# A change to a kernel

A Trainium2 kernel in Tile for eight cores. Each change is traced through the code before it is run; then its result is given, and at the end why.

## The inputs

From the reference program:

~~~python
kernel_name = 'mk_sandwich_d2_jaxref_r4_a6207f'
~~~

The reference program's inputs, by name, type and shape, before any split over the cores:

~~~text
L0_attn_x: bfloat16 [2, 1024, 512]
L0_attn_Wq: bfloat16 [512, 512]
L0_attn_bq: bfloat16 [512]
L0_attn_Wkv: bfloat16 [512, 128]
L0_attn_bkv: bfloat16 [128]
L0_ffn_w1: bfloat16 [1408, 512]
L0_ffn_w2: bfloat16 [1408, 512]
L0_ffn_w3: bfloat16 [512, 1408]
L1_attn_q_w: bfloat16 [512, 512]
L1_attn_kv_w: bfloat16 [256, 512]
L1_attn_c_w: bfloat16 [512, 512]
L1_ffn_w_gate: bfloat16 [512, 2048]
L1_ffn_w_up: bfloat16 [512, 2048]
L1_ffn_w_down: bfloat16 [2048, 512]
~~~

## The kernel

This version passes the check below.

~~~python
import numpy as np
import ml_dtypes
from concourse import mybir
import concourse.bass as bass
BF = mybir.dt.bfloat16
F32 = mybir.dt.float32
I32 = mybir.dt.int32
ACT = mybir.ActivationFunctionType
ALU = mybir.AluOpType
AX = mybir.AxisListType
ALL8 = ("core_a", "core_b", "hbm")
GROUPS = [list(range(8))]
D = 512
NH0 = 1408
HS = NH0 // 8
NI = 2048
EPS = 1e-5
PIECES = ((0, 2), (2, 6), (6, 11))
def input_shard_spec():
    return {
        "L0_ffn_w1": (ALL8, None),
        "L0_ffn_w2": (ALL8, None),
        "L0_ffn_w3": (None, ALL8),
    }
def _tables():
    inv = 1.0 / (10000.0 ** (2.0 * np.arange(16, dtype=np.float32) / 32.0))
    rope = np.zeros((8, 128, 2, 256), np.float32)
    offs = np.zeros((8, 16), np.int32)
    msk = np.zeros((8, 128, 40), np.float32)
    d = np.arange(128) % 32 // 2
    for c in range(8):
        b, j = c // 4, 3 - c % 4
        pos = np.concatenate([np.arange(128) + 128 * j, np.arange(128) + 128 * (7 - j)]).astype(np.float32)
        ang = pos[None, :] * inv[d][:, None].astype(np.float32)
        rope[c, :, 0] = np.cos(ang)
        rope[c, :, 1] = np.sin(ang)
        for t in range(3):
            if j > t:
                core, half, qo = 4 * b + 3 - t, 0, 0
            else:
                core, half, qo = 4 * b + t - j, 1, 128
            offs[c, t] = core * 512 + half * 256
            offs[c, 8 + t] = qo
            msk[c, :, t] = 1.0 if j > t else 0.0
            msk[c, :, 4 + t] = 0.0 if j > t else 1.0
        offs[c, 12] = 4 * b
        for a in range(2):
            own = (j, 7 - j)[a]
            for i in range(8):
                kb = (3 - i % 4, 4 + i % 4)[i // 4]
                msk[c, :, 8 + 16 * a + 2 * i] = 1.0 if kb < own else 0.0
                msk[c, :, 9 + 16 * a + 2 * i] = 1.0 if kb == own else 0.0
    ident = np.eye(128, dtype=np.float32)
    tri = (np.arange(128)[:, None] <= np.arange(128)[None, :]).astype(np.float32)
    i = np.arange(32)
    sel = np.broadcast_to((i[None, None, :] % 4 == np.arange(4)[None, :, None]), (128, 4, 32)).reshape(128, 128)
    p = np.arange(128)
    spread = np.stack([(p[:, None] // 32 == p[None, :] // 32) & (p[:, None] % 32 == r) for r in range(4)], 1).reshape(128, 512)
    bf = ml_dtypes.bfloat16
    cst = np.concatenate([ident, tri, sel.astype(np.float32), spread.astype(np.float32), tri.T, (p[:, None] // 32 == np.arange(4)[None, :]).astype(np.float32)], 1)
    return rope.reshape(8, 128, 512).astype(bf), offs, msk, cst.astype(bf)
def kernel(tc, ins, outs):
    nc = tc.nc
    x, out = ins["L0_attn_x"], outs[0]
    rope_np, offs_np, msk_np, cst_np = _tables()
    rope_d = nc.inline_tensor(rope_np, name="ropetab")
    offs_d = nc.inline_tensor(offs_np, name="offstab")
    msk_d = nc.inline_tensor(msk_np, name="msktab")
    cst_d = nc.inline_tensor(cst_np, name="csttab")
    def after(inst, prereq):
        tc.add_manual_dep(inst.ins, prereq.ins.name,
                          mybir.DependencyInfo(mybir.DependencyClass.Sync, mybir.DependencyReason.DATA), reason="order")
    with tc.sbuf_pool(name="sb", bufs=1) as sb, tc.sbuf_pool(name="wk", bufs=2) as wk, \
         tc.psum_pool(name="pbig", bufs=2) as pbig, tc.psum_pool(name="pacc", bufs=2) as pacc:
        turn = [0]
        def acc(shape, dt=F32):
            turn[0] ^= 1
            return pacc.tile(shape, dt, name="acc" if turn[0] else "bcc")
        nc.scalar.preload_act_table_set("natural_log_exp_and_others")
        kvg = sb.tile([128, 8, 512], BF, name="kvg")
        ofull = [sb.tile([128, 8, n], BF, name=f"ofull{t}") for t, n in ((0, D), (1, D // 2), (2, D // 2))]
        gnorm = sb.tile([1, 8, 1], F32, name="gnorm")
        f0_cm = tc.sbuf_pool(name="f0", bufs=1)
        f0 = f0_cm.__enter__()
        e0_cm = tc.sbuf_pool(name="e0", bufs=1, side="right")
        e0 = e0_cm.__enter__()
        gall = f0.tile([8, 4], F32, name="gall")
        w12g = [f0.tile([128, 8, 8, 16 * (j1 - j0)], BF, name=f"w12g{i}") for i, (j0, j1) in enumerate(PIECES)]
        w3ga = f0.tile([128, 8, D], BF, name="w3ga")
        w3gb = f0.tile([128, 3, D], BF, name="w3gb")
        def bcast(cc, i, dst, src, pat, full, **sizes):
            inc = cc.remote_dma_broadcast_einops(dst, src, remote_sem=cc.sems[i], repeat=pat, sizes=sizes or None)
            cc.wait_inc(cc.sems[i], inc, acquire=[full])
        with tc.collective(replica_groups=GROUPS, shared_outs=[t[:] for t in (gall, *w12g, w3ga, w3gb)], sems=6) as cc:
            w1s = e0.tile([88, 2, D], BF, name="w1s")
            w2s = e0.tile([88, 2, D], BF, name="w2s")
            w3s = e0.tile([128, 4, HS], BF, name="w3s")
            nc.sync.dma_start(out=w1s[:], in_=ins["L0_ffn_w1"].rearrange("(s p) d -> p s d", p=88))
            nc.sync.dma_start(out=w2s[:], in_=ins["L0_ffn_w2"].rearrange("(s p) d -> p s d", p=88))
            nc.sync.dma_start(out=w3s[:], in_=ins["L0_ffn_w3"].rearrange("(o p) h -> p o h", p=128))
            pid = nc.sync.partition_id()
            b_ = pid // 4
            j_ = pid % 4
            xa = sb.tile([128, 2, D], BF, name="xa")
            nc.sync.dma_start(out=xa[:, 0, :], in_=x[bass.ds(b_, 1), bass.ds(384 - j_ * 128, 128), :].rearrange("a p d -> (a p) d"))
            nc.sync.dma_start(out=xa[:, 1, :], in_=x[bass.ds(b_, 1), bass.ds(512 + j_ * 128, 128), :].rearrange("a p d -> (a p) d"))
            cst = sb.tile([128, 1028], BF, name="cst")
            nc.sync.dma_start(out=cst[:], in_=cst_d[:, :])
            ident, tri, sel, spread, low, grp = cst[:, 0:128], cst[:, 128:256], cst[:, 256:384], cst[:, 384:896], cst[:, 896:1024], cst[:, 1024:1028]
            wkv = sb.tile([128, 4, 128], BF, name="wkv")
            nc.sync.dma_start(out=wkv[:], in_=ins["L0_attn_Wkv"].rearrange("(k p) c -> p k c", p=128))
            bkv = sb.tile([1, 128], BF, name="bkv")
            nc.sync.dma_start(out=bkv[:], in_=ins["L0_attn_bkv"][:].unsqueeze(0))
            ones_f = sb.tile([128, 128], F32, name="ones_f")
            nc.vector.memset(ones_f[:], 1.0)
            ones_b = sb.tile([128, 128], BF, name="ones_b")
            nc.vector.memset(ones_b[:], 1.0)
            nhalf = sb.tile([128, 1], F32, name="nhalf")
            nc.vector.memset(nhalf[:], -0.5)
            epst = sb.tile([128, 1], F32, name="epst")
            nc.vector.memset(epst[:], EPS)
            wu_ps = pbig.tile([128, 2, 512], F32, name="big")
            warm = sb.tile([128, 512], BF, name="warm")
            nc.vector.memset(warm[:], 0.0)
            for _ in range(8):
                nc.tensor.matmul(wu_ps[:, 0], lhsT=warm[:, 0:128], rhs=warm[:], start=True, stop=True)
            last = {}
            def switch_tables(name):
                last["table"] = nc.scalar.preload_act_table_set(name)
                after(last["table"], last["act"])
            def ln_coef(src, eps=EPS, on_act=False):
                st = wk.tile([128, 6], F32, name="st", bufs=4)
                mv = wk.tile([128, 2], F32, name="mv", bufs=8)
                ve = wk.tile([128, 1], F32, name="ve", bufs=4)
                rs = wk.tile([128, 1], F32, name="rs", bufs=8)
                nc.vector.bn_stats(st[:], src)
                nc.vector.bn_aggr(mv[:], st[:])
                if on_act:
                    nc.scalar.activation(out=ve[:], in_=mv[:, 1:2], func=ACT.Ln, bias=epst[:], scale=1.0)
                    last["act"] = nc.scalar.activation(out=rs[:], in_=ve[:], func=ACT.Exp, scale=-0.5)
                else:
                    nc.vector.tensor_scalar(out=ve[:], in0=mv[:, 1:2], scalar1=eps, scalar2=None, op0=ALU.add)
                    nc.gpsimd.tensor_tensor(out=rs[:], in0=ve[:], in1=nhalf[:], op=ALU.pow)
                return mv[:, 0:1], rs[:]
            def norm(dst, src, coef):
                nc.vector.tensor_scalar(out=dst, in0=src, scalar1=coef[0], scalar2=coef[1], op0=ALU.subtract, op1=ALU.mult)
            def transpose_to(dst, src, eng="v", nm=None):
                pt = pacc.tile([128, 4, 128], BF, name=nm) if nm else acc([128, 4, 128], BF)
                for k in range(4):
                    last["tp"] = nc.tensor.transpose(out=pt[:, k, :], in_=src[:, k * 128:(k + 1) * 128], identity=ident)
                if eng == "v":
                    nc.vector.tensor_copy(dst, pt[:])
                else:
                    last["act"] = nc.scalar.copy(out=dst, in_=pt[:])
            def add_ln(y, xprev, xnew, eps, on_act=True):
                m, rs = ln_coef(y, eps)
                xs = wk.tile([128, D], F32, name="xs")
                nc.vector.scalar_tensor_tensor(out=xs[:], in0=y, scalar=rs, in1=xprev, op0=ALU.mult, op1=ALU.add)
                xn = wk.tile([128, D], BF, name="xn")
                norm(xn[:], xs[:], ln_coef(xs[:]))
                c = wk.tile([128, 1], F32, name="c")
                nc.vector.scalar_tensor_tensor(out=c[:], in0=m, scalar=-1.0, in1=rs, op0=ALU.mult, op1=ALU.mult)
                if on_act:
                    nc.scalar.activation(out=xnew, in_=xs[:], func=ACT.Identity, bias=c[:], scale=1.0)
                else:
                    nc.vector.tensor_scalar(out=xnew, in0=xs[:], scalar1=c[:], scalar2=None, op0=ALU.add)
                return xn
            ps = sb.tile([128, 3], F32, name="ps")
            nc.vector.memset(ps[:], 0.0)
            junk = e0.tile([128, 2, D], BF, name="junk")
            nc.scalar.activation(out=junk[0:88], in_=w1s[:], func=ACT.Abs, accum_out=ps[0:88, 0:1])
            nc.vector.tensor_reduce(out=ps[0:88, 1:2], in_=w2s[:], axis=AX.XY, op=ALU.add, apply_absolute_value=True)
            nc.scalar.activation(out=junk[:].rearrange("p a b -> p (a b)")[:, 0:4 * HS], in_=w3s[:].rearrange("p o h -> p (o h)"), func=ACT.Abs, accum_out=ps[:, 2:3])
            gp = acc([1, 4])
            nc.tensor.matmul(gp[:, 0:3], lhsT=ones_f[:, 0:1], rhs=ps[:], start=True, stop=True)
            gs = sb.tile([1, 4], F32, name="gs")
            nc.scalar.copy(out=gs[:, 0:3], in_=gp[:, 0:3])
            bcast(cc, 0, gall[:, 0:3], gs[:, 0:3], "R p f -> S (R p) f", gall[:])
            scale_sent = cc.last_trigger
            qws = f0.tile([128, 4, D], BF, name="qws")
            after(nc.sync.dma_start(out=qws[:], in_=ins["L1_attn_q_w"].rearrange("(o p) d -> p o d", p=128)), scale_sent)
            kvws = f0.tile([128, 2, D], BF, name="kvws")
            after(nc.sync.dma_start(out=kvws[:], in_=ins["L1_attn_kv_w"].rearrange("(o p) d -> p o d", p=128)), scale_sent)
            msk = sb.tile([128, 40], F32, name="msk")
            after(nc.sync.dma_start(out=msk[:], in_=msk_d[bass.ds(pid, 1), :, :].rearrange("a p f -> (a p) f")), scale_sent)
            rope = sb.tile([128, 2, 256], BF, name="rope")
            after(nc.sync.dma_start(out=rope[:], in_=rope_d[bass.ds(pid, 1), :, :].rearrange("a p (s f) -> (a p) s f", s=2)), scale_sent)
            x1 = sb.tile([128, 2, D], F32, name="x1")
            xn1T = sb.tile([128, 4, 256], BF, name="xn1T")
            wv = wkv[:].rearrange("p k (g two d) -> p k g two d", g=4, two=2)
            bv = bkv[:].rearrange("o (g two d) -> o g two d", g=4, two=2)
            xns = [wk.tile([128, D], BF, name="xn") for t in range(2)]
            for t in range(2):
                norm(xns[t][:], xa[:, t, :], ln_coef(xa[:, t, :], on_act=True))
            w12r = e0.tile([128, 2, 4, HS], BF, name="w12r")
            pw = pbig.tile([128, 2, 512], F32, name="big")
            pwv = pw[:].bitcast(BF)
            for wi, ws in ((0, w1s), (1, w2s)):
                for k in range(4):
                    for s in range(2):
                        nc.tensor.transpose(out=pwv[:, wi, k * HS + s * 88:k * HS + (s + 1) * 88], in_=ws[:, s, k * 128:(k + 1) * 128], identity=ident[0:88, 0:88])
                nc.scalar.copy(out=w12r[:, wi].rearrange("p k h -> p (k h)"), in_=pwv[:, wi, 0:4 * HS])
            thp = pw[:, 0, 500:504]
            nc.tensor.matmul(thp[:, 0:3], lhsT=ones_f[0:8, :], rhs=gall[:, 0:3], start=True, stop=True)
            th = sb.tile([128, 3], F32, name="th")
            nth = sb.tile([128, 3], F32, name="nth")
            n_el = float(NH0 * D)
            nc.vector.tensor_scalar(out=th[:], in0=thp[:, 0:3], scalar1=0.5 / n_el, scalar2=0.5e-8, op0=ALU.mult, op1=ALU.add)
            nc.vector.tensor_scalar(out=nth[:], in0=thp[:, 0:3], scalar1=-0.5 / n_el, scalar2=-0.5e-8, op0=ALU.mult, op1=ALU.add)
            vps = []
            for t in range(2):
                xnT = wk.tile([128, 4, 128], BF, name="xnT")
                transpose_to(xnT[:], xns[t][:])
                vp = acc([128, 64])
                for k in range(4):
                    nc.tensor.matmul(vp[:], lhsT=xnT[:, k, :], rhs=wv[:, k, :, 1, :], start=(k == 0), stop=False)
                nc.tensor.matmul(vp[:], lhsT=ones_b[0:1, :], rhs=bv[:, :, 1, :], start=False, stop=True)
                vps.append(vp)
            w3ra = e0.tile([128, D], BF, name="w3ra")
            w3rb = e0.tile([48, D], BF, name="w3rb")
            pw = pbig.tile([128, 2, 512], F32, name="big")
            pwv = pw[:].bitcast(BF)
            for o in range(4):
                nc.tensor.transpose(out=pwv[:, 0, o * 128:(o + 1) * 128], in_=w3s[:, o, 0:128], identity=ident)
                nc.tensor.transpose(out=pwv[0:48, 1, o * 128:(o + 1) * 128], in_=w3s[:, o, 128:HS], identity=ident)
            nc.scalar.copy(out=w3ra[:], in_=pwv[:, 0, 0:512])
            nc.scalar.copy(out=w3rb[:], in_=pwv[0:48, 1, 0:512])
            def ternary(dst, src, wi, tmp):
                p = src.shape[0]
                nc.vector.tensor_scalar(out=tmp, in0=src, scalar1=nth[0:p, wi:wi + 1], scalar2=None, op0=ALU.is_lt)
                nc.vector.tensor_scalar(out=dst, in0=src, scalar1=th[0:p, wi:wi + 1], scalar2=None, op0=ALU.is_gt)
                nc.vector.tensor_tensor(out=dst, in0=dst, in1=tmp, op=ALU.subtract)
            jpairs = [(0, 1), (2, 3), (4, 5), (6, 7), (8, 9), (10,)]
            def gather(js):
                i = next(i for i, p in enumerate(PIECES) if p[0] <= js[0] < p[1])
                res = []
                for j in js:
                    jj = j - PIECES[i][0]
                    wj = f0.tile([128, 8, 8, 16], BF, name="wj", bufs=5)
                    nc.vector.tensor_copy(wj[:].rearrange("p w r q -> p r w q"), w12g[i][:, :, :, jj * 16:(jj + 1) * 16])
                    res.append(wj)
                return res
            def send_piece(i):
                j0, j1 = PIECES[i]
                n = 16 * (j1 - j0)
                q = e0.tile([128, 2, 4, n], BF, name=f"w12q{i}")
                tmp = e0.tile([128, 2, 4, n], BF, name=f"w12t{i}")
                for wi in range(2):
                    ternary(q[:, wi], w12r[:, wi, :, j0 * 16:j1 * 16], wi, tmp[:, wi])
                bcast(cc, 1 + i, w12g[i][:].rearrange("p r w f -> p r (w f)"), q[:].rearrange("p w k f -> p (w k f)"), "R p f -> S p R f", w12g[i][:])
            send_piece(0)
            filler = acc([128, 512])
            for _ in range(15):
                nc.tensor.matmul(filler[:], lhsT=warm[:, 0:128], rhs=warm[:], start=True, stop=True)
            for t in range(2):
                vn = wk.tile([128, 4, 1, 16], F32, name="vn")
                norm(vn[:].rearrange("p g o d -> p (g o d)"), vps[t][:], ln_coef(vps[t][:], on_act=True))
                nc.vector.tensor_tensor(out=x1[:, t, :].rearrange("p (g h d) -> p g h d", g=4, h=8),
                                        in0=xa[:, t, :].rearrange("p (g h d) -> p g h d", g=4, h=8),
                                        in1=vn[:].to_broadcast([128, 4, 8, 16]), op=ALU.add)
            for t in range(2):
                xn = wk.tile([128, D], BF, name="xn")
                m, rs = ln_coef(x1[:, t, :], on_act=True)
                nb = wk.tile([128, 1], F32, name="nb")
                nc.vector.scalar_tensor_tensor(out=nb[:], in0=m, scalar=-1.0, in1=rs, op0=ALU.mult, op1=ALU.mult)
                last["act"] = nc.scalar.activation(out=xn[:], in_=x1[:, t, :], func=ACT.Identity, bias=nb[:], scale=rs)
                transpose_to(xn1T[:, :, t * 128:(t + 1) * 128], xn[:], "s")
                if t == 0:
                    filler = acc([128, 4, 128])
                    for _ in range(6):
                        nc.tensor.matmul(filler[:], lhsT=warm[:, 0:128], rhs=xn1T[:, :, 0:128], start=True, stop=True)
            send_piece(1)
            wj0 = gather(jpairs[0])
            send_piece(2)
            w3qa = e0.tile([128, D], BF, name="w3qa")
            w3qb = e0.tile([48, D], BF, name="w3qb")
            w3ta = e0.tile([128, D], BF, name="w3ta")
            w3tb = e0.tile([48, D], BF, name="w3tb")
            ternary(w3qa[:], w3ra[:], 2, w3ta[:])
            ternary(w3qb[:], w3rb[:], 2, w3tb[:])
            bcast(cc, 4, w3ga[:], w3qa[:], "R (j q) o -> S (R q) j o", w3ga[:], j=8, q=16)
            bcast(cc, 5, w3gb[:], w3qb[:], "R (j q) o -> S (R q) j o", w3gb[:], j=3, q=16)
            w3_sent = cc.last_trigger
        with tc.collective(replica_groups=GROUPS, shared_outs=[t[:] for t in (kvg, gnorm, *ofull)], sems=5) as cc:
            qwT = sb.tile([128, 4, D], BF, name="qwT")
            qwR = sb.tile([128, 4, D], BF, name="qwR")
            kvT = sb.tile([128, 4, 256], BF, name="kvT")
            kwR = sb.tile([128, 4, 128], BF, name="kwR")
            cwT = sb.tile([128, 4, D], BF, name="cwT")
            def rotated(dst, src):
                d2 = dst.rearrange("p k (c two) -> p k c two", two=2)
                s2 = src.rearrange("p k (c two) -> p k c two", two=2)
                nc.scalar.mul(out=d2[:, :, :, 0], in_=s2[:, :, :, 1], mul=-1.0)
                nc.scalar.copy(out=d2[:, :, :, 1], in_=s2[:, :, :, 0])
            def prep_kv(k):
                pt = acc([128, 2, 128], BF)
                for o in range(2):
                    nc.tensor.transpose(out=pt[:, o, :], in_=kvws[:, o, k * 128:(k + 1) * 128], identity=ident)
                nc.scalar.copy(out=kvT[:, k, :], in_=pt[:].rearrange("p o c -> p (o c)"))
            def prep_q(k):
                pt = acc([128, 4, 128], BF)
                for o in range(4):
                    nc.tensor.transpose(out=pt[:, o, :], in_=qws[:, o, k * 128:(k + 1) * 128], identity=ident)
                nc.scalar.copy(out=qwT[:, k, :].rearrange("p (r g d) -> p g r d", g=4, r=4), in_=pt[:].rearrange("p g (r d) -> p g r d", r=4))
            def prep_c(r):
                pt = acc([128, 4, 128], BF)
                for o in range(4):
                    nc.tensor.transpose(out=pt[:, o, :], in_=cwp[:, o, r * 128:(r + 1) * 128], identity=ident)
                nc.scalar.copy(out=cwT[:, r, :], in_=pt[:].rearrange("p o c -> p (o c)"))
            prep = [lambda k=k: (prep_kv(k), prep_q(k)) for k in range(4)]
            e0_cm.__exit__(None, None, None)
            f1_cm = tc.sbuf_pool(name="f1", bufs=1, side="right", reuse_waits="tile")
            f1 = f1_cm.__enter__()
            offs = sb.tile([1, 16], I32, name="offs")
            after(nc.sync.dma_start(out=offs[:], in_=offs_d[bass.ds(pid, 1), :]), w3_sent)
            wg = f1.tile([128, 4, NI], BF, name="wg")
            wu = f1.tile([128, 4, NI], BF, name="wu")
            wd = f1.tile([128, 4, 4, D], BF, name="wd")
            cws, cwp = wd[:, 3], wd[:, 2]
            after(nc.sync.dma_start(out=cws, in_=ins["L1_attn_c_w"].rearrange("(o p) d -> p o d", p=128)), w3_sent)
            for k in range(4):
                after(nc.sync.dma_start(out=wg[:, k], in_=ins["L1_ffn_w_gate"][k * 128:(k + 1) * 128, :]), w3_sent)
                after(nc.sync.dma_start(out=wu[:, k], in_=ins["L1_ffn_w_up"][k * 128:(k + 1) * 128, :]), w3_sent)
            switch_tables("exp_and_others")
            hd = f0.tile([128, 11, 256], BF, name="hd")
            def hidden(js, wjs):
                pgu = pbig.tile([128, 2, 2, 256], F32, name="big")
                for jn in range(len(js)):
                    for wi in range(2):
                        for k in range(4):
                            nc.tensor.matmul(pgu[:, jn, wi, :], lhsT=wjs[jn][:, wi * 4 + k].rearrange("p r q -> p (r q)"), rhs=xn1T[:, k, :], start=(k == 0), stop=(k == 3))
                return pgu
            with tc.manual_schedule(engines={mybir.EngineType.PE, mybir.EngineType.Activation, mybir.EngineType.DVE}):
                wjs = [wj0, gather(jpairs[1])]
                pgu = hidden(jpairs[0], wjs.pop(0))
                for n, js in enumerate(jpairs):
                    m = len(js)
                    sg = f0.tile([128, 2, 256], F32, name="sg", bufs=2)
                    after(nc.scalar.activation(out=sg[:, 0:m], in_=pgu[:, 0:m, 0, :], func=ACT.Tanh, scale=0.5), last["table"])
                    if n + 1 < len(jpairs):
                        nxt = hidden(jpairs[n + 1], wjs.pop(0))
                    if prep:
                        prep.pop(0)()
                    if n + 2 < len(jpairs):
                        wjs.append(gather(jpairs[n + 2]))
                    nc.vector.scalar_tensor_tensor(out=hd[:, js[0]:js[0] + m, :], in0=sg[:, 0:m], scalar=1.0, in1=pgu[:, 0:m, 1, :], op0=ALU.add, op1=ALU.mult)
                    pgu = nxt
                o0 = []
                for t in range(2):
                    o = acc([128, D])
                    for j in range(11):
                        w3 = w3ga[:, j, :] if j < 8 else w3gb[:, j - 8, :]
                        nc.tensor.matmul(o[:], lhsT=hd[:, j, t * 128:(t + 1) * 128], rhs=w3, start=(j == 0), stop=(j == 10))
                    o0.append(o)
                idle = acc([128, 512])
                for _ in range(14):
                    nc.tensor.matmul(idle[:], lhsT=warm[:, 0:128], rhs=warm[:], start=True, stop=True)
            rotated(kwR[:], kvT[:, :, 0:128])
            rotated(qwR[:], qwT[:])
            x2 = sb.tile([128, 2, D], F32, name="x2")
            xn2T = sb.tile([128, 4, 256], BF, name="xn2T")
            kvo = sb.tile([128, 512], BF, name="kvo")
            qT = sb.tile([128, 4, 256], BF, name="qT")
            for t in range(2):
                xn = add_ln(o0[t][:], x1[:, t, :], x2[:, t, :], 4 * EPS)
                transpose_to(xn2T[:, :, t * 128:(t + 1) * 128], xn[:], "s")
                if t == 0:
                    idle = pbig.tile([128, 2, 512], F32, name="big")
                    def linger(k, inst):
                        with tc.issue_after(inst.ins):
                            for _ in range(k):
                                nc.tensor.matmul(idle[:, 0], lhsT=warm[:, 0:128], rhs=warm[:], start=True, stop=True)
                    linger(2, last["tp"])
                tk = slice(t * 128, (t + 1) * 128)
                pk = acc([128, 3, 128])
                for i, w in ((0, kvT), (1, kwR)):
                    for k in range(4):
                        nc.tensor.matmul(pk[:, i, :], lhsT=w[:, k, 0:128], rhs=xn2T[:, k, tk], start=(k == 0), stop=(k == 3))
                for k in range(4):
                    last["kv"] = nc.tensor.matmul(pk[:, 2, :], lhsT=xn2T[:, k, tk], rhs=kvT[:, k, 128:256], start=(k == 0), stop=(k == 3))
                if t == 0:
                    linger(4, last["kv"])
                kt1 = wk.tile([128, 128], F32, name="kt1")
                kt2 = wk.tile([128, 128], F32, name="kt2")
                nc.vector.tensor_tensor(out=kt1[:], in0=pk[:, 0, :], in1=rope[:, 0, tk], op=ALU.mult)
                nc.vector.tensor_tensor(out=kt2[:], in0=pk[:, 1, :], in1=rope[:, 1, tk], op=ALU.mult)
                nc.vector.tensor_tensor(out=kvo[:, t * 256:t * 256 + 128], in0=kt1[:], in1=kt2[:], op=ALU.add)
                nc.scalar.copy(out=kvo[:, t * 256 + 128:t * 256 + 256], in_=pk[:, 2, :])
            bcast(cc, 0, kvg[:], kvo[:], "R p f -> S p R f", kvg[:])
            kv_sent = cc.last_trigger
            kv_sent = cc.last_trigger
            f0_cm.__exit__(None, None, None)
            f2_cm = tc.sbuf_pool(name="f2", bufs=1, reuse_waits="tile")
            f2 = f2_cm.__enter__()
            scale = 1.0 / float(np.sqrt(32.0))
            limit = (60.0 / scale) ** 2
            gk_own = sb.tile([1, 1], F32, name="gkown")
            gq = sb.tile([1, 1], F32, name="gq")
            def exp_scale(q2, k2, name):
                ok = sb.tile([1, 1], F32, name=name + "k")
                nc.vector.tensor_scalar(out=ok[:], in0=q2, scalar1=k2, scalar2=limit, op0=ALU.mult, op1=ALU.is_le)
                ps_ = acc([128, 1])
                nc.tensor.matmul(ps_[:], lhsT=ones_f[0:1, :], rhs=ok[:], start=True, stop=True)
                fs = sb.tile([128, 1], F32, name=name + "s")
                nc.vector.tensor_scalar(out=fs[:], in0=ps_[:], scalar1=scale, scalar2=None, op0=ALU.mult)
                return fs, ps_
            def square_sums(nrm, src, n):
                sq = f2.tile([128, 4, 128], BF, name="sq", bufs=2)
                nc.scalar.activation(out=sq[:, 0:n], in_=src, func=ACT.Square)
                for i in range(n):
                    nc.tensor.matmul(nrm[:, i, :], lhsT=sq[:, i, :], rhs=grp, start=True, stop=True)
            def largest(dst, nrm):
                mx = wk.tile([128, 1], BF, name="nmx")
                nc.vector.tensor_reduce(out=mx[:], in_=nrm, axis=AX.XY, op=ALU.max)
                row = acc([1, 128])
                nc.tensor.matmul(row[:], lhsT=mx[:], rhs=ident, start=True, stop=True)
                nc.vector.tensor_reduce(out=dst, in_=row[:], axis=AX.X, op=ALU.max)
            for o in range(4):
                nc.scalar.copy(out=cwp[:, o].rearrange("p (r g d) -> p g r d", g=4, r=4), in_=cws[:, o, :].rearrange("p (g r d) -> p g r d", g=4, r=4))
            knrm = acc([128, 2, 4])
            square_sums(knrm[:], kvo[:].rearrange("p (t f) -> p t f", t=2)[:, :, 0:128], 2)
            largest(gk_own[:], knrm[:])
            bcast(cc, 3, gnorm[:], gk_own[:], "R p f -> S p R f", gnorm[:])
            norm_sent = cc.last_trigger
            qnrm = [acc([128, 4, 4]) for _ in range(2)]
            for t in range(2):
                tk = slice(t * 128, (t + 1) * 128)
                pq = pbig.tile([128, 2, 4, 128], F32, name="big")
                for i, w in ((0, qwT), (1, qwR)):
                    for r in range(4):
                        for k in range(4):
                            last["q"] = nc.tensor.matmul(pq[:, i, r, :], lhsT=w[:, k, r * 128:(r + 1) * 128], rhs=xn2T[:, k, tk], start=(k == 0), stop=(k == 3))
                qt1 = wk.tile([128, 4, 128], BF, name="qt1")
                qt2 = wk.tile([128, 4, 128], BF, name="qt2")
                nc.vector.tensor_tensor(out=qt1[:], in0=pq[:, 0], in1=rope[:, 0, tk].unsqueeze(1).to_broadcast([128, 4, 128]), op=ALU.mult)
                nc.vector.tensor_tensor(out=qt2[:], in0=pq[:, 1], in1=rope[:, 1, tk].unsqueeze(1).to_broadcast([128, 4, 128]), op=ALU.mult)
                nc.vector.tensor_tensor(out=qT[:, :, tk], in0=qt1[:], in1=qt2[:], op=ALU.add)
                square_sums(qnrm[t][:], qT[:, :, tk], 4)
            with tc.issue_after(last["q"].ins):
                for r in range(4):
                    prep_c(r)
            for k in range(4):
                after(nc.sync.dma_start(out=wd[:, k], in_=ins["L1_ffn_w_down"][k * 512:(k + 1) * 512, :].rearrange("(p r) h -> p r h", r=4)), norm_sent)
            gk = sb.tile([1, 1], F32, name="gk")
            nc.vector.tensor_reduce(out=gk[:], in_=gnorm[:].rearrange("p r f -> p (r f)"), axis=AX.X, op=ALU.max)
            gqt = sb.tile([1, 2], F32, name="gqt")
            for t in range(2):
                largest(gqt[:, t:t + 1], qnrm[t][:])
            nc.vector.tensor_tensor(out=gq[:], in0=gqt[:, 0:1], in1=gqt[:, 1:2], op=ALU.max)
            fs_all, ok_ps = exp_scale(gq[:], gk[:], "all")
            okb = sb.tile([128, 1], F32, name="okb")
            nc.vector.tensor_copy(okb[:], ok_ps[:])
            flag = sb.tile([1, 1], I32, name="flag")
            nc.vector.tensor_scalar(out=flag[:], in0=gq[:], scalar1=gk[:], scalar2=limit, op0=ALU.mult, op1=ALU.is_gt)
            vals = {}
            for i, hi_ in [(t, 4096 - 256) for t in range(3)] + [(8 + t, 128) for t in range(3)] + [(12, 4)]:
                vals[i] = nc.gpsimd.value_load(offs[0:1, i:i + 1], min_val=0, max_val=hi_)
            Z, O = [None, None], [None, None]
            slots, n_acc, tot = [], {0: 0, 1: 0}, {}
            qA, qB = qT[:, :, 0:128], qT[:, :, 128:256]
            probs = {}
            def scores(n):
                kb, qb, diag, _ = slots[n]
                P = f2.tile([128, 4, 4, 128], BF, name="P", bufs=4)
                for half in range(2):
                    sp = pbig.tile([128, 2, 4, 128], F32, name="big")
                    for gi in range(2):
                        g = 2 * half + gi
                        nc.tensor.matmul(sp[:, gi], lhsT=kb[32 * g:32 * g + 32, :], rhs=qb[32 * g:32 * g + 32], start=True, stop=True, tile_position=(32 * g, 0))
                    last["act"] = nc.scalar.activation(out=P[:, 2 * half:2 * half + 2], in_=sp[:], func=ACT.Exp, scale=fs_all[:])
                    if half == 0:
                        yield
                if diag:
                    last["tri"] = nc.vector.tensor_tensor(out=P[:].rearrange("p g r q -> p (g r) q"), in0=P[:].rearrange("p g r q -> p (g r) q"),
                                            in1=tri.unsqueeze(1).to_broadcast([128, 16, 128]), op=ALU.mult)
                probs[n] = P
                yield
            def weigh(n):
                P = probs.pop(n)
                for i, (a, vblk, sblk) in enumerate(slots[n][3]):
                    if i == 1:
                        yield
                    st, sp_ = n_acc[a] == 0, n_acc[a] == tot[a] - 1
                    n_acc[a] += 1
                    for g in range(4):
                        nc.tensor.matmul(O[a][32 * g:32 * g + 32], lhsT=vblk[:, 32 * g:32 * g + 32], rhs=P[:, g], start=st, stop=sp_, tile_position=(0, 32 * g))
                    if len(slots[n][3]) == 1:
                        yield
                    for r in range(4):
                        for g in range(4):
                            nc.tensor.matmul(Z[a][32 * g:32 * g + 32], lhsT=sblk[:, 32 * r:32 * r + 32], rhs=P[:, g, r, :], start=st and r == 0, stop=sp_ and r == 3, tile_position=(0, 32 * g))
                yield
            oT = sb.tile([128, 2, 4, 128], BF, name="oT")
            oS = f2.tile([128, 2, 4, 128], BF, name="oS")
            nc.gpsimd.memset(oS[:], 0.0)
            x3 = sb.tile([128, 2, D], F32, name="x3")
            xn3T = sb.tile([128, 2, 4, 128], BF, name="xn3T")
            def invert_sums(a):
                rz = wk.tile([128, 128], BF, name="rz")
                with nc.allow_low_precision(reason="1 / Z is a bf16 matmul operand"):
                    nc.vector.reciprocal(rz[:], Z[a][:])
                return rz
            def finish_attention(a, rz):
                rb = pacc.tile([128, 4, 128], F32, name=("acc", "bcc")[a])
                for r in range(4):
                    nc.tensor.matmul(rb[:, r, :], lhsT=spread[:, r * 128:(r + 1) * 128], rhs=rz[:], start=True, stop=True)
                rbs = wk.tile([128, 4, 128], F32, name="rbs")
                if a == 0:
                    nc.vector.tensor_scalar(out=rbs[:], in0=rb[:], scalar1=okb[:], scalar2=None, op0=ALU.mult)
                else:
                    nc.scalar.mul(out=rbs[:], in_=rb[:], mul=okb[:])
                nc.vector.tensor_tensor(out=oT[:, a], in0=O[a][:], in1=rbs[:], op=ALU.mult)
                nc.vector.tensor_tensor(out=oT[:, a], in0=oT[:, a], in1=oS[:, a], op=ALU.add)
            def safe_attention():
                kst = f2.tile([128, 4, 256], BF, name="P", bufs=4)
                nc.gpsimd.tensor_copy(kst[:], kvg[:, bass.ds(vals[12], 4), 0:256])
                kst2 = f2.tile([128, 4, 256], BF, name="kst")
                nc.gpsimd.tensor_copy(kst2[:], kvg[:, bass.ds(vals[12], 4), 256:512])
                bias = f2.tile([128, 2, 8, 128], BF, name="P", bufs=4)
                for a in range(2):
                    for i in range(8):
                        c0 = 8 + 16 * a + 2 * i
                        nc.vector.tensor_scalar(out=bias[:, a, i, :], in0=low, scalar1=msk[:, c0 + 1:c0 + 2], scalar2=msk[:, c0:c0 + 1], op0=ALU.mult, op1=ALU.add)
                nc.vector.tensor_scalar(out=bias[:], in0=bias[:], scalar1=1.0, scalar2=1e30, op0=ALU.subtract, op1=ALU.mult)
                oq = f2.tile([128, 8, 128], BF, name="d", bufs=2)
                bf_, of_ = bias[:].rearrange("p a i k -> p (a i k)"), oq[:].rearrange("p n c -> p (n c)")
                qf_ = qT[:].rearrange("p r t -> p (r t)")
                blocks = [(kst, kst2)[i // 4][:, i % 4] for i in range(8)]
                with tc.For_i(0, 2, 1) as a, tc.For_i(0, 4, 1) as r:
                    at = r * 256 + a * 128
                    qc = f2.tile([128, 128], BF, name="qc")
                    nc.vector.tensor_copy(qc[:], qf_[:, bass.ds(at, 128)])
                    bc = f2.tile([128, 8, 128], BF, name="sgl", bufs=2)
                    nc.vector.tensor_copy(bc[:].rearrange("p i k -> p (i k)"), bf_[:, bass.ds(a * 1024, 1024)])
                    oc = f2.tile([128, 128], BF, name="oc")
                    for g in range(4):
                        gs_ = slice(32 * g, 32 * g + 32)
                        sp = pbig.tile([128, 2, 4, 128], F32, name="big")
                        for i, kk in ((0, kst), (1, kst2)):
                            nc.tensor.matmul(sp[:, i], lhsT=qc[gs_, :], rhs=kk[gs_, :, 0:128], start=True, stop=True, tile_position=(32 * g, 0))
                        sm = [f2.tile([128, 4, 128], F32, name="h", bufs=3) for _ in range(2)]
                        mx = wk.tile([128, 4], F32, name="mx")
                        for i in range(2):
                            nc.vector.tensor_tensor(out=sm[i][:], in0=sp[:, i], in1=bc[:, 4 * i:4 * i + 4, :], op=ALU.add)
                            nc.vector.tensor_reduce(out=mx[:, i:i + 1], in_=sm[i][:], axis=AX.XY, op=ALU.max)
                        nc.vector.tensor_tensor(out=mx[:, 2:3], in0=mx[:, 0:1], in1=mx[:, 1:2], op=ALU.max)
                        nc.vector.tensor_scalar(out=mx[:, 3:4], in0=mx[:, 2:3], scalar1=-scale, scalar2=None, op0=ALU.mult)
                        pr = f2.tile([128, 8, 128], BF, name="ab", bufs=2)
                        zz = wk.tile([128, 4], F32, name="zz")
                        for i in range(2):
                            nc.scalar.activation(out=pr[:, 4 * i:4 * i + 4, :], in_=sm[i][:], func=ACT.Exp, scale=scale, bias=mx[:, 3:4], accum_out=zz[:, i:i + 1])
                        nc.vector.tensor_tensor(out=zz[:, 2:3], in0=zz[:, 0:1], in1=zz[:, 1:2], op=ALU.add)
                        nc.vector.reciprocal(zz[:, 3:4], zz[:, 2:3])
                        pt = pacc.tile([128, 8, 128], BF, name="acc")
                        for i in range(8):
                            nc.tensor.transpose(out=pt[:, i, :], in_=pr[:, i, :], identity=ident)
                        pT = f2.tile([128, 8, 128], BF, name="up", bufs=2)
                        nc.vector.tensor_copy(pT[:], pt[:])
                        po = pacc.tile([128, 32], F32, name="bcc")
                        for i in range(8):
                            nc.tensor.matmul(po[:], lhsT=pT[:, i, :], rhs=blocks[i][:, 128 + 32 * g:160 + 32 * g], start=(i == 0), stop=(i == 7))
                        nc.vector.tensor_scalar(out=oc[:, gs_], in0=po[:], scalar1=zz[:, 3:4], scalar2=None, op0=ALU.mult)
                    nc.vector.tensor_copy(of_[:, bass.ds(at, 128)], oc[:])
                pt = pacc.tile([128, 8, 128], BF, name="acc")
                for n in range(8):
                    nc.tensor.transpose(out=pt[:, n, :], in_=oq[:, n, :], identity=ident)
                nc.vector.tensor_copy(oS[:].rearrange("p a r t -> p r a t"), pt[:].rearrange("p (r a) t -> p r a t", a=2))
            def project(a):
                po = pacc.tile([128, D], F32, name=("acc", "bcc")[a])
                for r in range(4):
                    nc.tensor.matmul(po[:], lhsT=oT[:, a, r, :], rhs=cwT[:, r, :], start=(r == 0), stop=(r == 3))
                yield
                m, rs = ln_coef(po[:], EPS)
                yield
                xs = wk.tile([128, D], F32, name="xs")
                nc.vector.scalar_tensor_tensor(out=xs[:], in0=po[:], scalar=rs, in1=x2[:, a, :], op0=ALU.mult, op1=ALU.add)
                co = ln_coef(xs[:])
                yield
                xn = wk.tile([128, D], BF, name="xn")
                norm(xn[:], xs[:], co)
                yield xn
                c = wk.tile([128, 1], F32, name="c")
                nc.vector.scalar_tensor_tensor(out=c[:], in0=m, scalar=-1.0, in1=rs, op0=ALU.mult, op1=ALU.mult)
                nc.vector.tensor_scalar(out=x3[:, a, :], in0=xs[:], scalar1=c[:], scalar2=None, op0=ALU.add)
                yield
            def transposed(a, xn):
                transpose_to(xn3T[:, a], xn[:], nm=("acc", "bcc")[a], eng="vs"[a])
            wgv = wg[:].rearrange("p k (b c r) -> p k b r c", b=4, r=4)
            wuv = wu[:].rearrange("p k (b c r) -> p k b r c", b=4, r=4)
            st = [{} for _ in range(8)]
            def U(n):
                a, b = n // 4, n % 4
                if n % 3 != 2:
                    big = pbig.tile([128, 2, 4, 128], F32, name="big")
                    pg = [big[:, 0], big[:, 1]]
                else:
                    pg = [pacc.tile([128, 4, 128], F32, name=nm)[:] for nm in ("acc", "bcc")]
                for wi, w in ((0, wgv), (1, wuv)):
                    for r in range(4):
                        for k in range(4):
                            nc.tensor.matmul(pg[wi][:, r, :], lhsT=w[:, k, b, r, :], rhs=xn3T[:, a, k, :], start=(k == 0), stop=(k == 3))
                st[n]["pg"] = pg
            def S(n):
                pg = st[n].pop("pg")
                sg = f2.tile([128, 4, 128], F32, name="sgl", bufs=2)
                nc.scalar.activation(out=sg[:], in_=pg[0], func=ACT.Silu)
                h = f2.tile([128, 4, 128], F32, name="h", bufs=3)
                if n in (0, 1, 4, 7):
                    nc.vector.tensor_tensor(out=h[:], in0=sg[:], in1=pg[1], op=ALU.mult)
                else:
                    up = f2.tile([128, 4, 128], F32, name="up", bufs=2)
                    nc.scalar.copy(out=up[:], in_=pg[1])
                    nc.gpsimd.tensor_tensor(out=h[:], in0=sg[:], in1=up[:], op=ALU.mult)
                st[n]["h"] = h
            def B(n):
                ab = f2.tile([128, 4, 128], F32, name="ab", bufs=2)
                for r in range(4):
                    nc.scalar.activation(out=ab[:, r, :], in_=st[n]["h"][:, r, :], func=ACT.Abs, scale=1.0 - r * 2.0 ** -22)
                st[n]["ab"] = ab
            def M(n):
                abv = st[n]["ab"][:].rearrange("p (a two) t -> p a two t", two=2)
                hi = f2.tile([128, 2, 128], F32, name="hi", bufs=2)
                lo = f2.tile([128, 2, 128], F32, name="lo", bufs=2)
                nc.vector.tensor_tensor(out=hi[:], in0=abv[:, :, 0, :], in1=abv[:, :, 1, :], op=ALU.max)
                nc.vector.tensor_tensor(out=lo[:], in0=abv[:, :, 0, :], in1=abv[:, :, 1, :], op=ALU.min)
                m1 = f2.tile([128, 128], F32, name="m1", bufs=2)
                m2 = f2.tile([128, 128], F32, name="m2", bufs=2)
                nc.vector.tensor_tensor(out=m1[:], in0=hi[:, 0, :], in1=hi[:, 1, :], op=ALU.min)
                nc.vector.tensor_tensor(out=m2[:], in0=lo[:, 0, :], in1=lo[:, 1, :], op=ALU.max)
                nc.vector.tensor_tensor(out=m1[:], in0=m1[:], in1=m2[:], op=ALU.max)
                st[n]["m"] = m1
            def G(n):
                d = f2.tile([128, 4, 128], F32, name="d", bufs=2)
                (nc.vector if n == 7 else nc.gpsimd).tensor_tensor(out=d[:], in0=st[n].pop("ab")[:], in1=st[n].pop("m")[:].unsqueeze(1).to_broadcast([128, 4, 128]), op=ALU.subtract)
                st[n]["d"] = d
            def X(n):
                nc.vector.scalar_tensor_tensor(out=(hsA, hsB)[n // 4][:, n % 4], in0=st[n].pop("d")[:], scalar=0.0, in1=st[n].pop("h")[:], op0=ALU.is_ge, op1=ALU.mult)
            def busy(k):
                stir = pbig.tile([128, 2, 4, 128], F32, name="big")
                for _ in range(k):
                    nc.tensor.matmul(stir[:, 0], lhsT=warm[:, 0:128], rhs=warm[:], start=True, stop=True)
            def ffn1_down(a, hs):
                of = acc([128, D])
                for b in range(4):
                    if a == 1 and b > 0:
                        busy((0, 4, 3, 1)[b])
                    for r in range(4):
                        nc.tensor.matmul(of[:], lhsT=hs[:, b, r, :], rhs=wd[:, b, r, :], start=(b == 0 and r == 0), stop=(b == 3 and r == 3))
                return of
            def finish_ffn1(a, of):
                m, rs = ln_coef(of[:])
                yield
                y = wk.tile([128, D], F32, name="xs")
                res = wk.tile([128, D], BF, name="res")
                if a == 0:
                    mr = wk.tile([128, 1], F32, name="nb")
                    nc.scalar.mul(out=mr[:], in_=m, mul=rs)
                    nc.scalar.mul(out=mr[:], in_=mr[:], mul=-1.0)
                    nc.scalar.activation(out=y[:], in_=of[:], func=ACT.Identity, bias=mr[:], scale=rs)
                    nc.gpsimd.tensor_tensor(out=res[:], in0=y[:], in1=x3[:, a, :], op=ALU.add)
                    bcast(cc, 1, ofull[0][:], res[:], "R p f -> S p R f", ofull[0][:])
                    for b in range(2):
                        for j in range(4):
                            nc.sync.dma_start(out=out[b, (3 - j) * 128:(4 - j) * 128, :], in_=ofull[0][:, 4 * b + j, :])
                else:
                    for hf in range(2):
                        cs = slice(hf * 256, hf * 256 + 256)
                        nc.vector.tensor_scalar(out=y[:, cs], in0=of[:, cs], scalar1=m, scalar2=rs, op0=ALU.subtract, op1=ALU.mult)
                        nc.vector.tensor_tensor(out=res[:, cs], in0=y[:, cs], in1=x3[:, a, cs], op=ALU.add)
                        bcast(cc, (2, 4)[hf], ofull[1 + hf][:], res[:, cs], "R p f -> S p R f", ofull[1 + hf][:])
                        for b in range(2):
                            (nc.sync, nc.scalar)[b].dma_start(out=out[b, 512:1024, cs].rearrange("(k p) d -> p k d", p=128), in_=ofull[1 + hf][:, 4 * b:4 * b + 4, :])
                yield
            unsafe = nc.values_load(flag[0:1, 0:1], min_val=0, max_val=1)
            with tc.If(unsafe != 0):
                safe_attention()
            with tc.issue_after(norm_sent.ins):
                kvf = kvg[:].rearrange("p r f -> p (r f)")
                dyn = []
                for t in range(3):
                    va = f2.tile([128, 128], BF, name=f"va{t}")
                    vb = f2.tile([128, 128], BF, name=f"vb{t}")
                    oa = f2.tile([128, 128], BF, name=f"oa{t}")
                    ob = f2.tile([128, 128], BF, name=f"ob{t}")
                    qd = f2.tile([128, 4, 128], BF, name=f"qd{t}")
                    kd = f2.tile([128, 256], BF, name=f"kd{t}")
                    nc.gpsimd.tensor_copy(qd[:], qT[:, :, bass.ds(vals[8 + t], 128)])
                    dyn.append((kd, va, vb, oa, ob, qd))
                for t in range(3):
                    kd, va, vb = dyn[t][0:3]
                    nc.gpsimd.tensor_copy(kd[:], kvf[:, bass.ds(vals[t], 256)])
                kst = f2.tile([128, 4, 256], BF, name="kst")
                nc.gpsimd.tensor_copy(kst[:], kvg[:, bass.ds(vals[12], 4), 0:256])
            slots += [
                (kvo[:, 0:128], qA, True, [(0, kvo[:, 128:256], sel)]),
                (kvo[:, 256:384], qB, True, [(1, kvo[:, 384:512], sel)]),
            ]
            for t in range(3):
                kd, va, vb, oa, ob, qd = dyn[t]
                slots.append((kd[:, 0:128], qd[:], False, [(0, va[:], oa[:]), (1, vb[:], ob[:])]))
            for k in range(4):
                slots.append((kst[:, k, 0:128], qB, False, [(1, kst[:, k, 128:256], sel)]))
            tot.update({a: sum(1 for s in slots for c in s[3] if c[0] == a) for a in (0, 1)})
            list(scores(0))
            with tc.issue_after(last["tri"].ins):
                for t in range(3):
                    kd, va, vb, oa, ob = dyn[t][0:5]
                    nc.vector.tensor_scalar(out=oa[:], in0=sel, scalar1=msk[:, t:t + 1], scalar2=None, op0=ALU.mult)
                    nc.vector.tensor_scalar(out=ob[:], in0=sel, scalar1=msk[:, 4 + t:5 + t], scalar2=None, op0=ALU.mult)
                    nc.vector.tensor_scalar(out=va[:], in0=kd[:, 128:256], scalar1=msk[:, t:t + 1], scalar2=None, op0=ALU.mult)
                    nc.vector.tensor_scalar(out=vb[:], in0=kd[:, 128:256], scalar1=msk[:, 4 + t:5 + t], scalar2=None, op0=ALU.mult)
            list(scores(2))
            for a, nm in ((0, "acc"), (1, "bcc")):
                Z[a] = pacc.tile([128, 128], F32, name=nm)
                O[a] = pacc.tile([128, 4, 128], F32, name=nm)
            seq = [0, 2, 3, 4, 1, 5, 6, 7, 8]
            for n in range(9):
                new, old = scores(seq[n + 2]) if n + 2 < 9 else iter((0, 0)), weigh(seq[n])
                for _ in range(2):
                    next(new)
                    next(old)
                if n == 3:
                    finish_attention(0, invert_sums(0))
                    pj = project(0)
                    for _ in range(3):
                        next(pj)
            switch_tables("silu_and_others")
            hsA = f2.tile([128, 4, 4, 128], BF, name="hsA")
            hsB = f2.tile([128, 4, 4, 128], BF, name="hsB")
            E = mybir.EngineType
            with tc.manual_schedule(engines={E.PE, E.DVE, E.Activation, E.Pool}):
                rz = invert_sums(1)
                xnA = next(pj)
                busy(4)
                transposed(0, xnA)
                next(pj)
                busy(2)
                finish_attention(1, rz)
                U(0)
                pj = project(1)
                next(pj)
                U(1)
                S(0)
                next(pj)
                B(0)
                M(0)
                G(0)
                S(1)
                next(pj)
                U(2)
                B(1)
                M(1)
                X(0)
                S(2)
                G(1)
                xnB = next(pj)
                U(3)
                S(3)
                B(2)
                busy(6)
                transposed(1, xnB)
                next(pj)
                M(2)
                X(1)
                G(2)
                busy(2)
                U(4)
                B(3)
                M(3)
                S(4)
                X(2)
                G(3)
                U(5)
                S(5)
                B(4)
                M(4)
                X(3)
                G(4)
                U(6)
                ofA = ffn1_down(0, hsA)
                U(7)
                S(6)
                B(5)
                M(5)
                X(4)
                fa = finish_ffn1(0, ofA)
                next(fa)
                G(5)
                B(6)
                next(fa)
                M(6)
                S(7)
                X(5)
                G(6)
                B(7)
                M(7)
                G(7)
                X(6)
                X(7)
                ofB = ffn1_down(1, hsB)
                fb = finish_ffn1(1, ofB)
                next(fb)
                next(fb)
            f2_cm.__exit__(None, None, None)
            f1_cm.__exit__(None, None, None)
~~~

## The check

Each version is built for the chip and then run in the instruction-level simulator with its race detector on. The run must end, and the outputs must be finite and agree with the reference within bounds. A version can fail by a data race, a semaphore race, a deadlock, NaN or inf, wrong values, a read of memory that it has not written, or a refusal by the build. The simulator fills memory that was never written with NaN and refuses most reads of bytes that still belong to an earlier tile. Tile gives a tile its slot at its first write; tiles of one tag take their slots in the order in which the code first writes them, while other ready work may be reordered; a deadlock over slots is found when the kernel is built.

## Change 1, to the kernel above

~~~diff
--- before.py
+++ after.py
@@ -671,6 +671,14 @@
                         for b in range(2):
                             (nc.sync, nc.scalar)[b].dma_start(out=out[b, 512:1024, cs].rearrange("(k p) d -> p k d", p=128), in_=ofull[1 + hf][:, 4 * b:4 * b + 4, :])
                 yield
+            for a, nm in ((0, "acc"), (1, "bcc")):
+                Z[a] = pacc.tile([128, 128], F32, name=nm)
+                O[a] = pacc.tile([128, 4, 128], F32, name=nm)
+            def spin(k):
+                for _ in range(k):
+                    fresh = n_acc[1] == 0
+                    nc.tensor.matmul(O[1][:], lhsT=warm[:, 0:128], rhs=warm[:], start=fresh, stop=fresh)
+            spin(14)
             unsafe = nc.values_load(flag[0:1, 0:1], min_val=0, max_val=1)
             with tc.If(unsafe != 0):
                 safe_attention()
@@ -701,7 +709,11 @@
             for k in range(4):
                 slots.append((kst[:, k, 0:128], qB, False, [(1, kst[:, k, 128:256], sel)]))
             tot.update({a: sum(1 for s in slots for c in s[3] if c[0] == a) for a in (0, 1)})
-            list(scores(0))
+            first = scores(0)
+            next(first)
+            spin(4)
+            next(first)
+            spin(4)
             with tc.issue_after(last["tri"].ins):
                 for t in range(3):
                     kd, va, vb, oa, ob = dyn[t][0:5]
@@ -709,16 +721,20 @@
                     nc.vector.tensor_scalar(out=ob[:], in0=sel, scalar1=msk[:, 4 + t:5 + t], scalar2=None, op0=ALU.mult)
                     nc.vector.tensor_scalar(out=va[:], in0=kd[:, 128:256], scalar1=msk[:, t:t + 1], scalar2=None, op0=ALU.mult)
                     nc.vector.tensor_scalar(out=vb[:], in0=kd[:, 128:256], scalar1=msk[:, 4 + t:5 + t], scalar2=None, op0=ALU.mult)
-            list(scores(2))
-            for a, nm in ((0, "acc"), (1, "bcc")):
-                Z[a] = pacc.tile([128, 128], F32, name=nm)
-                O[a] = pacc.tile([128, 4, 128], F32, name=nm)
+            second = scores(2)
+            next(second)
+            spin(4)
+            next(second)
+            spin(4)
+            SP = [(1, 1), (1, 1), (1, 1), (1, 1), (1, 1), (1, 1), (1, 1), (1, 1)]
             seq = [0, 2, 3, 4, 1, 5, 6, 7, 8]
             for n in range(9):
                 new, old = scores(seq[n + 2]) if n + 2 < 9 else iter((0, 0)), weigh(seq[n])
-                for _ in range(2):
+                for i in range(2):
                     next(new)
                     next(old)
+                    if n < 8:
+                        spin(SP[n][i])
                 if n == 3:
                     finish_attention(0, invert_sums(0))
                     pj = project(0)
~~~

### Trace

**Step 1. The hunks.**
- Hunk 1: the `Z[a]`/`O[a]` tile calls (PSUM pool `pacc`, tags "acc" and "bcc", bufs=2) move ahead of `tc.If(unsafe != 0)`. A new `spin(k)` issues k matmuls into `O[1]` from `warm`, and `spin(14)` runs before the branch.
- Hunk 2: `list(scores(0))` becomes two `next(first)` calls, each followed by `spin(4)`.
- Hunk 3: `list(scores(2))` becomes two `next(second)` calls, again with spins. The old tile calls go. `SP` is a table of eight (1, 1) pairs. The loop variable becomes `i`, and `spin(SP[n][i])` runs for n < 8.

**Step 2. Names and operand legality.**
`O`, `Z` and `n_acc = {0: 0, 1: 0}` are set before `scores` is defined, and `warm` is memset to 0.0 at the start, so every name exists before `spin(14)`. The output `O[1][:]` is [128, 4, 128] fp32, which is 512 columns and one 2 KiB bank. The moving operand is [128, 512] and the stationary one [128, 128], both bf16 in SBUF. `busy` already pairs a [128, 4, 128] output with `rhs=warm[:]`, and the counts match at 512. K and M are both 128, so the operands are legal.

**Step 3. PSUM room.**
`pbig` holds two tiles of 4 KiB, four banks. `pacc` holds two tags times two slots of one bank, four banks. The total of eight is unchanged, because no new tag appears.

**Step 4. Which slots move earlier?**
A slot is given at first write, so moving the `tile()` calls reserves nothing by itself. `Z[0]`, `O[0]` and `Z[1]` are still first written in `weigh`. Only `O[1]` is written earlier, by `spin(14)`, and it takes one "bcc" slot from there until the last read in `finish_attention(1, rz)`.

Can that first write get a slot? The earlier "bcc" tiles come from `acc()`, among them a norm tile, `row` and two of the `prep_c` tiles. Their readers (`largest`, the copy to `cwT`) all precede `spin(14)` in the code and need nothing from it. Anything behind `gk` needs the peers' `gnorm`, but `bcast(cc, 3, ...)` is sent before that point on every core. The slot therefore comes free and there is no cycle across cores.

**Step 5. Does the conditional block still fit its tiles?**
Inside `safe_attention`, `po = pacc.tile([128, 32], F32, name="bcc")` is written once per g while `O[1]` holds one of the two slots. One slot remains. For g=0, `po` is filled by eight matmuls and read by the `tensor_scalar` into `oc`, then released. For g=1 the next `po` takes that same slot, and likewise for g=2, g=3 and the next loop trip. The read of `po` needs only `zz` and `po` itself, never a later `po`, so one slot is slower but live. The "acc" `pt` tiles still see both "acc" slots, since `Z[0]` and `O[0]` are unwritten. No instruction in the branch touches `O[1]`.

**Step 6. Do the generators still do all their work?**
`scores` yields once after half 0 and once at the end, after `probs[n] = P`. Two `next` calls therefore run both halves, and for slot 0 (diag True) the `last["tri"]` assignment, before `tc.issue_after(last["tri"].ins)`. Nothing follows the final yield, so leaving it suspended loses nothing. Slot 2 is not diagonal and also sets `probs[2]`.

**Step 7. Accumulation into O[1], traced.**
The trips follow `seq = [0, 2, 3, 4, 1, 5, 6, 7, 8]`, and `tot[1]` is 1 + 3 + 4 = 8.
- Before the loop, 14 + 4·4 = 30 spins run with `n_acc[1] == 0`, so start and stop are both True and each writes zeros.
- n=0, slot 0 feeds only a=0. Two more spins write zeros with start.
- n=1, slot 2: the first `next(old)` does a=0 and stops at the `i == 1` yield, so the spin is still fresh. The second does a=1 with `st` True and raises `n_acc[1]` to 1. Its four matmuls with `tile_position=(0, 32 * g)` restart all four quadrants over all 512 columns. The spin after it has start=False and adds 0·0.
- n=4, slot 1 is a single entry: the first `next` does the O matmuls with `n_acc[1]` going 3 to 4, a spin adds zero, then Z is done and another spin adds zero.
- n=7, slot 7: `n_acc[1]` reaches 7, and spins add zero.
- n=8, slot 8: `st` False, `sp_` True as 7 == tot − 1. No spin follows, since `n < 8` is false, and `SP` is not indexed past 7.

Could a fresh spin clear a live partial sum? `n_acc[1] += 1` runs before the O matmuls in the same `next`, so no spin can see 0 after them.

**Step 8. Written bits.**
The Trainium skill's page on PSUM says `first_mm` clears the bits of the whole bank on the quadrants written, and a matmul without it adds where the bit is set. After n=1 all four quadrants and 512 columns are set, so a full-height spin with start=False adds zero everywhere. `Z[1]` lies in another bank, so fresh spins clear nothing of it. At no time do two groups share a quadrant of the bank.

**Step 9. Order on TensorE and row tiles.**
Does a spin sharing a bank with `weigh` risk a collision? The row-tile warning on that same page concerns different row tiles. Spins use K=128 and `weigh` uses K=128 at row position 0, so the rows are the same and only columns differ. The K=32 row-tiled matmuls of `scores` go to `pbig`. The TensorE page states that matmuls start and complete in program order, and Tile records write-after-write on `O[1]`, so spins and weights keep code order.

**Step 10. Readers of O[1].**
The only reader is `tensor_tensor(out=oT[:, a], in0=O[a][:], ...)` in `finish_attention(1, rz)`, after n=8. Its producer is the last `weigh(8)` matmul, which follows every spin on the queue. Between, no other engine touches this bank, so no bank conflict arises.

**Step 11. Later slot use.**
At n=3, `finish_attention(0, ...)` takes an "acc" slot once `Z[0]` is read by the reciprocal, and `project(0)` uses "acc" too. The "bcc" tag holds `O[1]` and `Z[1]` as before. `rb` for a=1 needs `Z[1]` released by `invert_sums(1)`, whose code is earlier in the manual order. `O[1]` is written before `Z[1]`, as the O matmuls come first in `weigh` anyway.

The new `i` loop variable hides no closure's `i`: `weigh`, `safe_attention` and `bcast` bind their own.

**Step 12. Weighing.**
The riskiest new access is the accumulating spin into the open `O[1]` group. It is closed by `fresh = n_acc[1] == 0` together with `nc.vector.memset(warm[:], 0.0)`. Next is the "bcc" slot held across the branch, closed by `po` needing only one slot. An objection to a full-height zero add over quadrant groups remains only a small residual. The forecast is that the version passes.

Verdict before the run: it passes the check (chance of passing: 88 in 100).

### Result

The version deadlocked.

~~~text
concourse.bass_interp.DeadlockException: Deadlock detected!
Tile bcc_1096 (needed by I-1014, BassTileConditionalBlock from kernel.py::683) is waiting for a slot of tag 'bcc' (without tag= or offset=, a tile's tag is its name) of pool 'pacc' (bufs=2); only 1 of that tag's slots is held (by bcc_985), but this control-flow block can't start until as many are free as its body uses.
If the tiles on a line above must be live at the same time, raise bufs= for their tag or give some of them another tag.
Core 0, ins I-1259, InstTensorCopy from kernel.py::701 deadlocked waiting for instruction I-1018, InstTensorCopy from kernel.py::518 to start in instruction I-1259
Core 0, ins I-1262, InstMatmult from kernel.py::469 deadlocked waiting for instruction I-1185, InstMatmult from kernel.py::540 to start in instruction I-1262
Core 0, ins I-1263, InstMatmult from kernel.py::469 deadlocked waiting for instruction I-1262, InstMatmult from kernel.py::469 to start in instruction I-1263
Core 0, ins I-1263, InstMatmult from kernel.py::469 deadlocked waiting for instruction I-1185, InstMatmult from kernel.py::540 to start in instruction I-1263
Core 0, ins I-1264, InstActivation from kernel.py::470 deadlocked waiting for instruction I-1262, InstMatmult from kernel.py::469 to complete in instruction I-1264
Core 0, ins I-1264, InstActivation from kernel.py::470 deadlocked waiting for instruction I-1263, InstMatmult from kernel.py::469 to complete in instruction I-1264
Core 0, ins I-1264, InstActivation from kernel.py::470 deadlocked waiting for instruction I-1185, InstMatmult from kernel.py::540 to start in instruction I-1264
Core 0, ins I-1264, InstActivation from kernel.py::470 deadlocked waiting for instruction I-1020, InstTensorScalarPtr from kernel.py::523 to start in instruction I-1264
Core 0, ins I-1270, InstMatmult from kernel.py::469 deadlocked waiting for instruction I-1262, InstMatmult from kernel.py::469 to start in instruction I-1270
[cut]
~~~

## Trying a fix

The message says that the block at line 683, `with tc.If(unsafe != 0):`, cannot start until as many 'bcc' slots are free as its body uses. In the body only `po` in `safe_attention` has that tag: four tiles per loop trip, so evidently both of the two slots. The change's `spin(14)` first writes `O[1]` before the block, so `bcc_985` is likely `O[1]`; its last read, in `finish_attention(1, rz)`, comes after the block. Neither can proceed. Step 5 wrongly let the block start with one slot. The waits of lines 701, 469 and 470 on 518, 540 and 523, all inside the body, follow; the list is cut. A repair must free the body from 'bcc'. Giving `po` the tag "acc", whose slots are both free there, keeps every spin.

~~~diff
--- before.py
+++ after.py
@@ -557,5 +557,5 @@
                         pT = f2.tile([128, 8, 128], BF, name="up", bufs=2)
                         nc.vector.tensor_copy(pT[:], pt[:])
-                        po = pacc.tile([128, 32], F32, name="bcc")
+                        po = pacc.tile([128, 32], F32, name="acc")
                         for i in range(8):
                             nc.tensor.matmul(po[:], lhsT=pT[:, i, :], rhs=blocks[i][:, 128 + 32 * g:160 + 32 * g], start=(i == 0), stop=(i == 7))
~~~

The body then asks for no 'bcc' slot, so `O[1]` may stay live across it. It still asks for at most two 'acc' slots; `Z[0]` and `O[0]` are unwritten there. `pt` and `po` alternate: `pt` is freed by the copy to `pT`, `po` by the write of `oc`, and neither needs a later tile. PSUM stays at eight banks. The hidden risk is the full-height zero adds into the open `O[1]` group, which look sound. Chance of passing: 85 in 100.

The patched version passed the check.

The run confirms that nothing else in the change fails the check; the patched version was not run on a chip. The patch cures the fault and keeps every spin. It gives up slots: in the branch `po` and `pt` now share the two "acc" slots. "A repair must free the body from 'bcc'" is too strong: first writing `O[1]` after the branch would also end the cycle.

## Why change 1 failed

The rule comes from the message: for a tag whose tiles in the body are all first written there, as 'bcc' here, a Tile `If` starts only when as many slots of it are free as its body uses. A tile that is first written before the block, not touched in its body, and last read by work that has to wait for the block, as `O[1]` is here, can never supply one.

Before change 1 `O[1]` was first written in `weigh`, after the branch, so both "bcc" slots could be free at the block's start although `po` stood there too.

On a chip. The build stops while the instructions are being ordered, so no program exists and nothing reaches a chip.

The trace in hindsight. Step 5 went wrong. It found the right place and the right held slot, then said "One slot remains" and "one slot is slower but live". It treated the branch as ordinary code in which each `po` takes a slot when the last is released. That was assumed, not checked: Tile schedules an `If` as one discrete unit, and the message shows that the block needs its slots free before it starts.

Step 4 closed only waits before the branch, so its "no cycle" left this one out. Step 12 repeated the error: "closed by `po` needing only one slot". The small doubt it kept, about full-height zero adds over quadrant groups, did not come true: the patched version keeps those adds and passes. The arithmetic of step 7, 30 spins before the loop and a `tot[1]` of 8, recounts correctly.

To carry over. When a change moves a tile's first write ahead of a Tile `If` while its last read stays after it, count the slots of that tag free at the block's start against the slots of it that the body uses, not against what the body could manage with by reuse.
